# A change to a kernel

A Trainium2 kernel in Tile for eight cores. Each change is traced through the code before it is run; then its result is given, and at the end why.

## The inputs

From the reference program:

~~~python
kernel_name = 'mk_adj_resnorm_d4_adj_r2_e2d566'
~~~

The reference program's inputs, by name, type and shape, before any split over the cores:

~~~text
x: bfloat16 [4096, 128]
adj: bfloat16 [4096, 4096]
L0_gnn_W_in: bfloat16 [128, 128]
L0_gnn_W_out: bfloat16 [128, 128]
L1_gnn_t: bfloat16 [1]
L1_gnn_alpha: bfloat16 [1]
L1_gnn_W: bfloat16 [128, 128]
L1_gnn_b: bfloat16 [128]
L2_gnn_W0: bfloat16 [3, 128, 128]
L2_gnn_b0: bfloat16 [128]
L2_gnn_W1: bfloat16 [3, 128, 128]
L2_gnn_b1: bfloat16 [128]
L3_gnn_beta1: bfloat16 [1]
L3_gnn_beta2: bfloat16 [1]
~~~

## The kernel

This version passes the check below.

~~~python
import heapq
from concourse import mybir
import concourse.bass as bass
from concourse.masks import make_identity
F32 = mybir.dt.float32
BF = mybir.dt.bfloat16
OP = mybir.AluOpType
ACT = mybir.ActivationFunctionType
AX = mybir.AxisListType
NC = 8
N = 4096
R = N // NC
H = 128
NT = R // 128
EPS = 1e-5
SHIFT = 20.0
BETA_MAX = 18.0
PIECE = 0.53
LAND = 1.8
CHUNK = 1.59
FIRST = 1.75
RS_AT = 2.2
def input_shard_spec():
    return {"adj": (("core_a", "core_b", "hbm"), None)}
def kernel(tc, ins, outs):
    nc = tc.nc
    with tc.sbuf_pool(name="persist", bufs=1) as sb, tc.sbuf_pool(name="work", bufs=4) as wk, \
            tc.psum_pool(name="psum", bufs=1) as ps:
        _body(tc, nc, ins, outs, sb, wk, ps)
class Line:
    def __init__(self):
        self.now, self.n, self.heap, self.free = 0.0, 0, [], {}
    def push(self, gen, at, rank=1, want=None, n=None, base=0.0):
        if n is None:
            self.n += 1
            n = self.n
        heapq.heappush(self.heap, (at, rank + base, n, gen, want, base))
    def add(self, gen, after=0.0, base=0.0):
        self.push(gen, self.now + after, base=base)
    def run(self):
        while self.heap:
            self.now, rank, n, gen, want, base = heapq.heappop(self.heap)
            if want:
                free = self.free.get(want[0], 0.0)
                if free > self.now + 1e-6:
                    self.push(gen, free, rank - base, want, n, base)
                    continue
                self.free[want[0]] = self.now + want[1]
            try:
                step = next(gen)
            except StopIteration:
                continue
            if isinstance(step, tuple):
                self.push(gen, self.now, step[2], step[:2], base=base)
            else:
                self.push(gen, self.now + step, base=base)
def on(engine, hop):
    def run(us, issue, wait=True, rank=0):
        yield (engine, us, rank)
        issue()
        if wait:
            yield us + hop
    return run
V, S, T, G = on("V", 0.14), on("S", 0.16), on("T", 0.17), on("G", 0.22)
def _body(tc, nc, ins, outs, sb, wk, ps):
    ps2 = tc.psum_pool(name="psum_small", bufs=1)
    psq = ps2.__enter__()
    adj, x = ins["adj"], ins["x"]
    ve, ac, pe, gp = nc.vector, nc.scalar, nc.tensor, nc.gpsimd
    def acc(name, dt=F32, w=512):
        return ps.tile([128, w], dt, name=name, tag="acc", bufs=4)
    def pq_(name, dt=F32, w=512):
        return psq.tile([128, w], dt, name=name, tag="pq", bufs=3)
    def tp_(name, dt=BF, w=512):
        return psq.tile([128, w], dt, name=name, tag="tp", bufs=1)
    A2 = [sb.tile([128, 2, NT, R], BF, name=f"A{q}") for q in range(NT)]
    A = [A2[c // 2][:, c % 2] for c in range(NC)]
    AT = sb.tile([128, NT, NC, R], BF, name="AT")
    X0 = sb.tile([128, NC, NT, H], BF, name="X0")
    xo = sb.tile([128, NT, H], BF, name="xo")
    ident = sb.tile([128, 128], BF, name="ident")
    make_identity(nc, ident[:])
    Win = sb.tile([128, H], BF, name="Win")
    for c in range(NC):
        rows = adj[:, c * R:(c + 1) * R].rearrange("(p t) j -> p t j", t=NT)
        if c == 0:
            for u in range(NT):
                nc.sync.dma_start(out=A[0][:, u, :], in_=rows[:, u, :])
            pid = nc.scalar.partition_id()
            nc.scalar.dma_start(out=xo[:], in_=x[bass.ds(pid * R, R), :].rearrange("(p t) f -> p t f", t=NT))
            nc.scalar.dma_start(out=Win[:], in_=ins["L0_gnn_W_in"][:, :])
        else:
            nc.sync.dma_start(out=A[c], in_=rows)
    sc = sb.tile([128, 3], BF, name="sc")
    for i, nm in enumerate(["L1_gnn_alpha", "L3_gnn_beta1", "L3_gnn_beta2"]):
        nc.sync.dma_start(out=sc[:, i:i + 1], in_=ins[nm][:].unsqueeze(0).to_broadcast([128, 1]))
    def wload(name, ap):
        w = sb.tile([128, H], BF, name=name)
        nc.sync.dma_start(out=w[:], in_=ap)
        return w
    Wout = wload("Wout", ins["L0_gnn_W_out"][:, :])
    W1n = wload("W1n", ins["L1_gnn_W"][:, :])
    b1bc = wload("b1bc", ins["L1_gnn_b"][:].unsqueeze(0).to_broadcast([128, H]))
    Wc = [[wload(f"Wc{l}{k}", ins[f"L2_gnn_W{l}"][k, :, :]) for k in range(3)] for l in range(2)]
    cb = []
    for l in range(2):
        t = sb.tile([128, H], BF, name=f"cb{l}")
        gp.memset(t[:], 0.0)
        nc.sync.dma_start(out=t[0:1, :], in_=ins[f"L2_gnn_b{l}"][:].unsqueeze(0))
        cb.append(t)
    ones = sb.tile([128, 128], BF, name="ones")
    gp.memset(ones[:], 1.0)
    mhalf = sb.tile([128, 2], F32, name="mhalf")
    gp.memset(mhalf[:], -0.5)
    def gbuf(name):
        return [sb.tile([128, NC, 258], BF, name=f"{name}{q}") for q in range(NT)]
    ga, gb_, gc = (gbuf(n) for n in ("ga", "gb", "gc"))
    G1, G2, GT, GH, GT2 = ([g[:, :, 0:H] for g in l] for l in (ga, gb_, gc, ga, gb_))
    GA = [[g[:] for g in l] for l in (gc, ga)]
    FO = [g[:, :, 0:2 * H].rearrange("p c (t f) -> p c t f", t=2) for g in gb_[:2]]
    PA = sb.tile([128, NC, R], BF, name="PA")
    RA = sb.tile([128, NC, R], BF, name="RA")
    PS = sb.tile([128, NC, 8], BF, name="PS")
    RS = sb.tile([128, NC, 8], BF, name="RS")
    XT = sb.tile([128, NT, 128], BF, name="XT")
    XW = sb.tile([128, NT, H], BF, name="XW")
    XN = [sb.tile([128, NT, 258], BF, name=f"XN{l}") for l in range(2)]
    XB = [sb.tile([128, NT, 128], BF, name=f"XB{l}") for l in range(2)]
    epsrow = sb.tile([128, 2], F32, name="epsrow")
    gp.memset(epsrow[:, 0:1], 0.0)
    gp.memset(epsrow[:, 1:2], EPS)
    for l in range(2):
        gp.memset(XN[l][:, :, 256:258], 1.0)
    nsem = 3 + 4 * 10
    with tc.collective(replica_groups=[list(range(NC))],
                       shared_outs=[g[:] for g in ga + gb_ + gc + [RA, RS, X0]], sems=nsem) as cc:
        semi = iter(cc.sems)
        link = [cc, semi]
        line = Line()
        arrive = {}
        def send(dst, src, key=None):
            if key is not None:
                arrive[key] = line.now + LAND
            cc, semi = link
            s = next(semi)
            inc = cc.remote_dma_broadcast_einops(dst, src, remote_sem=s, repeat="R p f -> S p R f")
            cc.wait_inc(s, inc, acquire=[dst])
        scf = sb.tile([128, 3], F32, name="scf")
        alpha = scf[:, 0:1]
        om_alpha = sb.tile([128, 1], F32, name="om_alpha")
        bh = sb.tile([128, 1], F32, name="bh")
        spare = sb.tile([128, 1], F32, name="spare")
        rs = sb.tile([128, NT, 6], F32, name="rs")
        asum = sb.tile([128, NT, R], F32, name="asum")
        E = mybir.EngineType
        order = tc.manual_schedule(engines={E.PE, E.DVE, E.Activation, E.Pool})
        order.__enter__()
        if True:
            warm = acc("warm")
            ac.activation(spare[:], mhalf[:, 0:1], ACT.Sqrt, scale=-1.0)
            for _ in range(8):
                pe.matmul(warm[:, 0:128], lhsT=ident[:], rhs=ident[:], start=True, stop=True)
            def swap(dst, src):
                t = next(semi)
                n = cc.remote_dma_broadcast_einops(dst[:], src[:], remote_sem=t, rearrange="R p S f -> S p R f")
                cc.wait_inc(t, n, acquire=[dst[:]])
            def x_turned():
                p = pq_("xt", BF)
                for u in range(NT):
                    pe.transpose(p[:, u * 128:(u + 1) * 128], xo[:, u, :], ident[:])
                ac.activation(XT[:], p[:].rearrange("p (t f) -> p t f", t=NT), ACT.Copy)
            def x_times_w():
                p = acc("xw")
                for u in range(NT):
                    pe.matmul(p[:, u * 128:(u + 1) * 128], lhsT=XT[:, u, :], rhs=Win[:], start=True, stop=True)
                ac.activation(XW[:], p[:].rearrange("p (t f) -> p t f", t=NT), ACT.Copy)
            def gather_xw():
                dst = X0[:].rearrange("p c t f -> p c (t f)")
                k = next(semi)
                n = cc.remote_dma_broadcast_einops(dst, XW[:].rearrange("p t f -> p (t f)"), remote_sem=k,
                                                   repeat="R p f -> S p R f")
                cc.wait_inc(k, n, acquire=[X0[:]])
            def column_side(c):
                pp = acc(f"pp{c}")
                for it in range(NT):
                    pe.matmul(pp[:], lhsT=xo[:, it, :], rhs=A[c][:, it, :], start=it == 0, stop=it == NT - 1)
                ac.activation(PA[:, c, 0:R], pp[:], ACT.Copy)
                if c == 4:
                    gather_xw()
                if 4 <= c <= 5:
                    gp.tensor_tensor(asum[:], A[3] if c == 4 else asum[:], A[c], op=OP.add)
                if c == NC - 1:
                    swap(RA, PA)
            pend = [(d, t) for d in (0, 1, 2, 6, 7, None) for t in range(NT)]
            dve = [1.0]
            def arrival(d):
                return 15.4 if d is None else FIRST * (d > 0) + CHUNK * d
            def row_sums(until):
                while pend and dve[0] + 0.3 <= until and max(arrival(pend[0][0]), dve[0]) + 0.3 <= until:
                    d, t = pend.pop(0)
                    dve[0] = max(arrival(d), dve[0]) + 0.34
                    junk = wk.tile([128, R], BF, name="junk", bufs=2)
                    k = 3 if d is None else d if d < 3 else d - 2
                    if d is None and t >= 2:
                        ac.activation(junk[:], asum[:, t, :], ACT.Copy, accum_out=rs[:, t, k:k + 1])
                        continue
                    ve.tensor_scalar(junk[:], (asum if d is None else A[d])[:, t, :], 1.0, None, op0=OP.mult,
                                     op1=OP.add, accum_out=rs[:, t, k:k + 1])
            def transposes(c, at):
                pts = [(tp_ if (2 * c + u) % 4 == 3 else pq_)(f"pt{c}_{u}", BF, 2 * R) for u in range(2)]
                steps = [(t, it) for it in range(NT) for t in range(NT)] if c == 0 else \
                    [(t, it) for t in range(NT) for it in range(NT)]
                for t, it in steps:
                    o = (t % 2) * R + it * 128
                    pe.transpose(pts[t // 2][:, o:o + 128], A[c][:, it, t:R:NT], ident[:])
                for t in range(NT):
                    src = pts[t // 2][:, (t % 2) * R:(t % 2 + 1) * R]
                    csl = PS[:, c, 2 * t:2 * t + 2].bitcast(F32)
                    if t % 2:
                        ac.activation(AT[:, t, c, :], src, ACT.Copy, accum_out=csl)
                    else:
                        row_sums(at + 0.27 * t + 0.4)
                        dve[0] = max(dve[0], at + 0.27 * t + 0.4) + 0.34
                        ve.tensor_scalar(AT[:, t, c, :], src, 1.0, None, op0=OP.mult, op1=OP.add, accum_out=csl)
                if c == NC - 1:
                    swap(RS, PS)
            clock, cols, turned = 2.0, 1, 1
            transposes(0, 0.5)
            column_side(0)
            x_turned()
            clock += 1.35
            while turned < NC:
                if cols < NC and clock >= CHUNK * cols + FIRST:
                    column_side(cols)
                    cols += 1
                elif turned < cols:
                    transposes(turned, clock)
                    turned += 1
                    if turned == 2:
                        x_times_w()
                else:
                    clock += 0.1
                    continue
                clock += 0.86 if clock < 4.8 else 1.05
                if turned == NC - 1:
                    ve.tensor_copy(out=scf[:], in_=sc[:])
                    ve.tensor_scalar(om_alpha[:], scf[:, 0:1], -1.0, 1.0, op0=OP.mult, op1=OP.add)
                    ve.tensor_scalar(bh[:], scf[:, 1:2], float(H) ** -0.5, None, op0=OP.mult)
            row_sums(999.0)
            line.free = {"V": dve[0] - clock + 0.4, "S": 1.5}
            yps = {}
            def l0_mm(it, c):
                if it not in yps:
                    yps[it] = acc(f"yp{it}")
                for q in range(NT):
                    pe.matmul(yps[it][:, 0:128], lhsT=AT[:, q, c, it * 128:(it + 1) * 128], rhs=X0[:, c, q, :],
                              start=(q, c) == (0, 0), stop=(q, c) == (NT - 1, NC - 1))
        dd, rr = (sb.tile([128, 2 * NT], F32, name=n) for n in ("dd", "rr"))
        inv1, od = (sb.tile([128, NT], F32, name=n) for n in ("inv1", "od"))
        deg, rrow, rcol = dd[:, 0:NT], rr[:, 0:NT], rr[:, NT:]
        def ln_stats(v, mv, rank=0):
            st = wk.tile([128, 6], F32, name="st")
            yield from V(0.2, lambda: ve.bn_stats(st[:], v), True, rank)
            yield from V(0.08, lambda: ve.bn_aggr(mv, st[:]), True, rank)
        def layernorm(v, dst, rank=0):
            mv = wk.tile([128, 2], F32, name="mv")
            yield from ln_stats(v, mv[:], rank)
            va = wk.tile([128, 1], F32, name="va")
            rstd = wk.tile([128, 1], F32, name="rstd")
            if rank:
                yield from V(0.07, lambda: ve.tensor_scalar(va[:], mv[:, 1:2], EPS, None, op0=OP.add), True, rank)
                yield from G(0.51, lambda: gp.tensor_tensor(rstd[:], va[:], mhalf[:, 0:1], op=OP.pow))
                yield from G(0.77, lambda: gp.tensor_scalar(dst, v, mv[:, 0:1], rstd[:], op0=OP.subtract, op1=OP.mult))
            else:
                yield from S(0.1, lambda: ac.activation(va[:], mv[:, 1:2], ACT.Sqrt, bias=EPS))
                yield from V(0.07, lambda: ve.reciprocal(rstd[:], va[:]))
                yield from V(0.26, lambda: ve.tensor_scalar(dst, v, mv[:, 0:1], rstd[:], op0=OP.subtract, op1=OP.mult))
        def load_table(fn):
            yield from S(1.5, lambda: ac.activation(spare[:], mhalf[:, 0:1], fn, scale=-1.0), False)
        def transposed(dst, src, scale=None):
            p = tp_("tp", BF, 128)[:, 0:128]
            yield from T(0.07, lambda: pe.transpose(p, src, ident[:]))
            kw = {} if scale is None else {"scale": scale}
            yield from S(0.2, lambda: ac.activation(dst, p, ACT.Copy, **kw))
        X1 = sb.tile([128, NT, H], BF, name="X1")
        X1T = sb.tile([128, NT, 128], BF, name="X1T")
        W1T = sb.tile([128, H], BF, name="W1T")
        big = sb.tile([1, 2], F32, name="big")
        flag = sb.tile([1, 1], mybir.dt.int32, name="flag")
        half = [asum[:, 2 * u:2 * u + 2, :] for u in range(2)]
        yo = XT[:].rearrange("p t f -> p (t f)")
        w0 = sb.tile([128, NT, H], F32, name="w0")
        ready = set()
        def small():
            yield 14.0
            z = wk.tile([128, NT], F32, name="zo")
            u = wk.tile([128, NT], F32, name="uo")
            for op in (lambda: ve.tensor_scalar(od[:], deg, alpha, om_alpha[:], op0=OP.mult, op1=OP.add),
                       lambda: ve.tensor_scalar(z[:], od[:], 0.0, None, op0=OP.is_equal),
                       lambda: ve.tensor_tensor(u[:], od[:], z[:], op=OP.add),
                       lambda: ve.reciprocal(inv1[:], u[:]),
                       lambda: ve.tensor_scalar(z[:], z[:], -1.0, 1.0, op0=OP.mult, op1=OP.add),
                       lambda: ve.tensor_tensor(inv1[:], inv1[:], z[:], op=OP.mult)):
                yield from V(0.08, op)
            yield 10.0
            for op in (lambda: ve.tensor_scalar(big[:], scf[0:1, 1:3], -1.0, None, op0=OP.mult),
                       lambda: ve.tensor_tensor(big[:], big[:], scf[0:1, 1:3], op=OP.max),
                       lambda: ve.tensor_tensor(big[:, 0:1], big[:, 0:1], big[:, 1:2], op=OP.max),
                       lambda: ve.tensor_scalar(flag[:], big[:, 0:1], BETA_MAX, None, op0=OP.is_gt)):
                yield from V(0.08, op)
        def out_side():
            yield RS_AT
            v3 = [RA[:, 2 * k:2 * k + 2, :] for k in range(4)]
            yield from G(2.1, lambda: gp.tensor_tensor(half[1], v3[2], v3[3], op=OP.add), False)
            yield from V(1.1, lambda: ve.tensor_tensor(half[0], v3[0], v3[1], op=OP.add), False)
            yield from V(0.1, lambda: ve.tensor_reduce(deg, rs[:], axis=AX.X, op=OP.add), False)
            yield from V(0.1, lambda: ve.tensor_reduce(dd[:, NT:], RS[:].bitcast(F32).rearrange("p r t -> p t r"),
                                                       axis=AX.X, op=OP.add))
            z, u = (wk.tile([128, 2 * NT], F32, name=n) for n in ("zd", "ud"))
            yield from V(0.07, lambda: ve.tensor_scalar(z[:], dd[:], 0.0, None, op0=OP.is_le))
            yield from V(0.08, lambda: ve.scalar_tensor_tensor(u[:], dd[:], 0.0, z[:], op0=OP.max, op1=OP.add))
            yield from V(0.12, lambda: ve.reciprocal(rr[:], u[:]))
            yield from V(1.1, lambda: ve.tensor_tensor(half[0], half[0], half[1], op=OP.add))
            yield from V(0.55, lambda: ve.tensor_tensor(yo, half[0][:, 0, :], half[0][:, 1, :], op=OP.add))
            for it in range(NT):
                p2 = pq_("p2")[:, 0:128]
                yield from T(0.07, lambda: pe.matmul(p2, lhsT=yo[:, it:R:NT], rhs=Wout[:], start=True, stop=True), False)
                line.add(out_add(it, p2), 0.24)
        def out_add(it, p2):
            yield from V(0.26, lambda: ve.scalar_tensor_tensor(w0[:, it, :], p2, rcol[:, it:it + 1], xo[:, it, :],
                                                               op0=OP.mult, op1=OP.add))
            ready.add(it)
        def l0_main():
            line.add(small())
            line.add(out_side())
            for it in range(NT):
                for c in range(NC):
                    yield from T(PIECE / 2, lambda: l0_mm(it, c), False, 1)
                if it == 1:
                    line.add(transposed(W1T[:], W1n[:]))
                line.add(l0_tail(it, yps[it]), PIECE / 2 + 0.17, 0.1 * it)
            yield from main()
        def l0_tail(it, yp):
            while it not in ready:
                yield 0.05
            v2 = wk.tile([128, H], F32, name="v2")
            yield from V(0.26, lambda: ve.scalar_tensor_tensor(v2[:], yp[:, 0:128], rrow[:, it:it + 1], w0[:, it, :],
                                                               op0=OP.mult, op1=OP.add))
            yield from layernorm(v2[:], X1[:, it, :])
            send(G1[it], X1[:, it, :], ("G1", it))
            yield from transposed(X1T[:, it, :], X1[:, it, :], om_alpha[:])
        def prod(G, key, tag, feat_major, emit, pre=None):
            p = [acc(f"{tag}{it}") for it in range(NT)]
            todo = {it: list(range(NT)) for it in range(NT)}
            while todo:
                pick = [(it, q) for it in todo for q in todo[it] if line.now >= arrive.get((key, q), 1e9)]
                if not pick:
                    yield 0.05
                    continue
                it, q = pick[0]
                first, last = len(todo[it]) == NT, len(todo[it]) == 1
                todo[it].remove(q)
                def some(cs):
                    for c in cs:
                        a = AT[:, q, c, it * 128:(it + 1) * 128]
                        g = G[q][:, c, :]
                        pe.matmul(p[it][:, 0:128], lhsT=g if feat_major else a, rhs=a if feat_major else g,
                                  start=first and c == 0, stop=last and c == NC - 1)
                for c in range(0, NC, 4):
                    yield from T(PIECE / 2, lambda: some(range(c, c + 4)), False, 1)
                if last:
                    del todo[it]
                    line.add(emit(it, p[it], p[it][:, 128:256]), PIECE / 2 + 0.17)
                    if pre:
                        yield from T(0.14, lambda: pre(it, p[it][:, 128:256]), False, 0)
                else:
                    yield PIECE / 2 - 0.1
        X2 = sb.tile([128, NT, H], BF, name="X2")
        X2T = sb.tile([128, NT, 128], BF, name="X2T")
        def pre1(it, pq):
            pe.matmul(pq, lhsT=X1T[:, it, :], rhs=W1T[:], start=True, stop=False)
        def emit1(it, p, pq):
            y = wk.tile([128, 128], BF, name="y1")
            yield from S(0.25, lambda: ac.activation(y[:], p[:, 0:128], ACT.Copy, scale=alpha))
            yield from T(0.07, lambda: pe.matmul(pq, lhsT=y[:], rhs=W1T[:], start=False, stop=True))
            v = wk.tile([128, H], F32, name="v0")
            yield from V(0.26, lambda: ve.scalar_tensor_tensor(v[:], pq, inv1[:, it:it + 1], b1bc[:],
                                                               op0=OP.mult, op1=OP.add))
            v2 = wk.tile([128, H], F32, name="v2")
            yield from V(0.2, lambda: ve.scalar_tensor_tensor(v2[:], v[:], 0.0, X1[:, it, :], op0=OP.max, op1=OP.add))
            yield from layernorm(v2[:], X2[:, it, :])
            send(G2[it], X2[:, it, :], ("G2", it))
            yield from transposed(X2T[:, it, :], X2[:, it, :])
        Hh = sb.tile([128, NT, H], BF, name="Hh")
        HhT = sb.tile([128, NT, 128], BF, name="HhT")
        turned, exped = [], set()
        def cheb(l, Gin, kin, Gt, kt, xT, tail):
            T1 = sb.tile([128, NT, H], BF, name=f"T1_{l}")
            T1T = sb.tile([128, NT, 128], BF, name=f"T1T_{l}")
            def emit_a(it, p, _):
                yield from V(0.26, lambda: ve.tensor_copy(out=T1[:, it, :], in_=p[:, 0:128]))
                send(Gt[it], T1[:, it, :], (kt, it))
                yield from transposed(T1T[:, it, :], T1[:, it, :])
                turned.append(it)
            def pre_b(it, pq):
                pe.matmul(pq, lhsT=ones[:], rhs=cb[l][:], start=True, stop=False)
                pe.matmul(pq, lhsT=xT[:, it, :], rhs=Wc[l][0][:], start=False, stop=False)
                pe.matmul(pq, lhsT=T1T[:, it, :], rhs=Wc[l][1][:], start=False, stop=False)
            def emit_b(it, p, pq):
                t2 = wk.tile([128, 128], BF, name="t2")
                yield from V(0.26, lambda: ve.scalar_tensor_tensor(t2[:], p[:, 0:128], 2.0, xT[:, it, :],
                                                                   op0=OP.mult, op1=OP.subtract))
                yield from T(0.07, lambda: pe.matmul(pq, lhsT=t2[:], rhs=Wc[l][2][:], start=False, stop=True))
                line.add(elu_exp(it, pq, e := wk.tile([128, H], F32, name="ee")), 0.0, 0.1 * it)
                yield from tail(it, pq, e, p)
            def elu_exp(it, pq, e):
                m = wk.tile([128, H], F32, name="em")
                yield from S(0.25, lambda: ac.activation(m[:], pq, ACT.Relu, scale=-1.0), False)
                yield 0.4
                yield from S(0.2, lambda: ac.activation(e[:], m[:], ACT.Exp, scale=-1.0))
                exped.add((l, it))
            yield from prod(Gin, kin, f"ca{l}_", False, emit_a)
            yield from prod(Gt, kt, f"cb{l}_", True, emit_b, pre_b)
        def tail_h(it, pq, e, p):
            r = wk.tile([128, H], F32, name="er")
            yield from V(0.26, lambda: ve.tensor_scalar(r[:], pq, 0.0, -1.0, op0=OP.max, op1=OP.add))
            while (0, it) not in exped:
                yield 0.05
            yield from V(0.25, lambda: ve.tensor_tensor(Hh[:, it, :], e[:], r[:], op=OP.add))
            send(GH[it], Hh[:, it, :], ("GH", it))
            yield from transposed(HhT[:, it, :], Hh[:, it, :])
        mine = {}
        def attn_send(l, it, xn, bank):
            p = bank[:, 256:320].bitcast(BF)
            yield from T(0.07, lambda: pe.transpose(p, xn, ident[:]))
            if l == 0:
                yield from S(0.2, lambda: ac.activation(XN[l][:, it, 0:128], p, ACT.Copy, scale=float(H) ** -0.5), False)
            else:
                yield from V(0.2, lambda: ve.tensor_copy(out=XN[l][:, it, 0:128], in_=p))
            if l == 0:
                yield from S(0.2, lambda: ac.activation(XB[l][:, it, :], p, ACT.Copy, scale=bh[:]), False)
            else:
                yield from V(0.17, lambda: ve.tensor_scalar(XB[l][:, it, :], XN[l][:, it, 0:128], scf[:, 2:3], None,
                                                            op0=OP.mult), False)
            send(GA[l][it][:, :, 0:128], XN[l][:, it, 0:128], (f"GA{l}", it))
            mine[l, it] = line.now + 0.3
        def tail_x3(it, pq, e, p):
            r = wk.tile([128, H], F32, name="er")
            yield from V(0.26, lambda: ve.scalar_tensor_tensor(r[:], pq, 0.0, X2[:, it, :], op0=OP.max, op1=OP.add), False)
            while (1, it) not in exped:
                yield 0.05
            v = wk.tile([128, H], F32, name="v2")
            yield from V(0.2, lambda: ve.tensor_tensor(v[:], r[:], e[:], op=OP.add))
            mv = wk.tile([128, 2], F32, name="mv")
            yield from ln_stats(v[:], mv[:])
            ab = wk.tile([128, 2], F32, name="ab")
            yield from V(0.07, lambda: ve.scalar_tensor_tensor(ab[:], mv[:, 1:2].to_broadcast([128, 2]),
                                                               1e-24 * EPS / H, epsrow[:], op0=OP.max, op1=OP.add))
            rs2 = wk.tile([128, 2], F32, name="rs2")
            yield from G(0.51, lambda: gp.tensor_tensor(rs2[:, 0:1], ab[:, 0:1], mhalf[:, 0:1], op=OP.pow))
            line.add(x3_norm(it, v, mv, ab, rs2))
            xn = wk.tile([128, H], BF, name="xn")
            yield from V(0.26, lambda: ve.tensor_scalar(xn[:], v[:], mv[:, 0:1], rs2[:, 0:1], op0=OP.subtract,
                                                        op1=OP.mult))
            yield from attn_send(0, it, xn[:], p)
        def x3_norm(it, v, mv, ab, rs2):
            yield from G(0.51, lambda: gp.tensor_tensor(rs2[:, 1:2], ab[:, 1:2], mhalf[:, 0:1], op=OP.pow))
            yield from V(0.26, lambda: ve.tensor_scalar(XN[0][:, it, 128:256], v[:], mv[:, 0:1], rs2[:, 1:2],
                                                        op0=OP.subtract, op1=OP.mult))
            send(GA[0][it][:, :, 128:258], XN[0][:, it, 128:258], ("GV0", it))
        def masks():
            for g in range(NC):
                q, c = g // 2, 4 * (g % 2)
                for u in range(0, 4, 2):
                    yield from V(0.35, lambda: ve.tensor_scalar(
                        A[g][:, u:u + 2, :], AT[:, q, c + u:c + u + 2, :], 0.0, 1e-30, op0=OP.is_gt, op1=OP.max),
                        False, 2)
                    yield 1.1
        def main():
            yield from prod(G1, "G1", "a1_", True, emit1, pre1)
            line.add(load_table(ACT.Exp), 3.8)
            line.add(masks(), 2.0)
            yield from cheb(0, G2, "G2", GT, "T1", X2T, tail_h)
            yield from cheb(1, GH, "GH", GT2, "T2", HhT, tail_x3)
            yield from attn((tail_a, tail_b))
        X4 = sb.tile([128, NT, H], BF, name="X4")
        scores = {}
        def score_bank():
            if not scores:
                ps2.__exit__(None, None, None)
                scores["ctx"] = tc.psum_pool(name="psum_scores", bufs=1, reuse_waits="tile")
                scores["pool"] = scores["ctx"].__enter__()
            return scores["pool"]
        def attn(tails):
            po, Ps, done = {}, {}, {}
            todo = [(l, it, q) for l in range(2) for it in range(NT) for q in range(NT)]
            total, groups = len(todo), []
            count = {}
            def score(s_, cs, l, it, q):
                for c in cs:
                    pe.matmul(s_[:, c, :], lhsT=GA[l][q][:, c, 0:128], rhs=XB[l][:, it, :], start=True, stop=True)
                return s_
            def soft(n, s_):
                l, it, q = groups[n]
                e = wk.tile([128, NC, 128], BF, name="e", bufs=3)
                P = wk.tile([128, NC, 128], BF, name="P", bufs=4)
                parts = 2 if n >= total - 2 else 1
                for u in range(parts):
                    k = slice(NC // parts * u, NC // parts * (u + 1))
                    yield from S(0.905 if parts == 1 else 0.48, lambda: ac.activation(
                        e[:, k, :], s_[:, k, :], ACT.Exp, bias=-SHIFT), False, 1)
                    if u == parts - 1:
                        done[n] = line.now + 0.95 / parts
                    yield 1.05 if parts == 1 else 0.63
                    b = slice(u, u + 1) if parts == 2 else slice(0, 2)
                    four = [t[:].rearrange("p (b k) i -> p b k i", b=2)[:, b] for t in (P, e)]
                    yield from V(0.61 / parts, lambda: ve.tensor_tensor(
                        four[0], four[1], A2[q][:, b, :, 128 * it:128 * (it + 1)], op=OP.min), u == parts - 1)
                Ps[n] = P
                if n == total - 1:
                    line.add(load_table(ACT.Sqrt))
            def pv(n, cs):
                l, it, q = groups[n]
                k = count[l, it] = count.get((l, it), 0) + (0 in cs)
                if k == 1 and 0 in cs:
                    po[l, it] = acc(f"po{l}_{it}")
                for c in cs:
                    pe.matmul(po[l, it][:, 0:129], lhsT=Ps[n][:, c, :], rhs=GA[l][q][:, c, 128:257],
                              start=k == 1 and c == 0, stop=k == NT and c == NC - 1)
            def may_score(l, it, q):
                if len(turned) < 2 * NT:
                    return False
                n = len(groups) - 2
                need = [mine.get((l, it), 1e9), arrive.get((f"GA{l}", q), 1e9), done.get(n, 1e9) if n >= 0 else 0.0]
                return line.now >= max(need)
            nv = 0
            while nv < total:
                n = len(groups)
                ready = [g for g in todo if may_score(*g)] if n - nv < 4 else []
                if ready:
                    todo.remove(ready[0])
                    groups.append(ready[0])
                    s_ = score_bank().tile([128, NC, 128], F32, name="s", tag="s", bufs=2)
                    for c in range(0, NC, 4):
                        yield from T(PIECE / 2, lambda: score(s_, range(c, c + 4), *ready[0]), False, 1)
                    line.add(soft(n, s_), PIECE / 2 + 0.17)
                elif nv in Ps:
                    for c in range(0, NC, 4):
                        yield from T(PIECE / 2, lambda: pv(nv, range(c, c + 4)), False, 1)
                    l, it, q = groups[nv]
                    nv += 1
                    if count[l, it] == NT:
                        line.add(tails[l](it, po[l, it]), PIECE / 2 + 0.17)
                else:
                    yield 0.05
        def tail_a(it, p):
            rz = wk.tile([128, 1], F32, name="rz")
            yield from V(0.07, lambda: ve.reciprocal(rz[:], p[:, 128:129]))
            z = wk.tile([128, H], F32, name="ya")
            yield from V(0.2, lambda: ve.tensor_scalar(z[:], p[:, 0:128], rz[:], None, op0=OP.mult))
            y = XN[1][:, it, 128:256]
            yield from V(0.2, lambda: ve.scalar_tensor_tensor(y, z[:], 0.3, z[:], op0=OP.mult, op1=OP.max))
            sq = wk.tile([128, H], F32, name="sq")
            ss = wk.tile([128, 2], F32, name="ss")
            yield from V(0.26, lambda: ve.scalar_tensor_tensor(sq[:], y, 1.0, y, op0=OP.mult, op1=OP.mult,
                                                               accum_out=ss[:, 0:1]), False)
            send(GA[1][it][:, :, 128:258], XN[1][:, it, 128:258], ("GV1", it))
            yield 0.4
            yield from V(0.07, lambda: ve.tensor_scalar(ss[:, 1:2], ss[:, 0:1], 1e-24, None, op0=OP.max))
            rn = wk.tile([128, 1], F32, name="rn")
            yield from G(0.51, lambda: gp.tensor_tensor(rn[:], ss[:, 1:2], mhalf[:, 0:1], op=OP.pow))
            xn = wk.tile([128, H], BF, name="xn")
            yield from V(0.17, lambda: ve.tensor_scalar(xn[:], y, rn[:], None, op0=OP.mult))
            yield from attn_send(1, it, xn[:], p)
        def tail_b(it, p):
            rz = wk.tile([128, 1], F32, name="rz")
            yield from V(0.07, lambda: ve.reciprocal(rz[:], p[:, 128:129]), False)
            y = wk.tile([128, H], F32, name="ya")
            z = wk.tile([128, H], F32, name="yz")
            v2 = wk.tile([128, H], F32, name="v2")
            rank = 0 if it == NT - 1 else 2
            yield from S(0.25, lambda: ac.activation(z[:], p[:, 0:128], ACT.Relu, scale=0.7))
            yield from V(0.26, lambda: ve.scalar_tensor_tensor(y[:], p[:, 0:128], 0.3, z[:], op0=OP.mult, op1=OP.add),
                         True, rank)
            yield from V(0.2, lambda: ve.scalar_tensor_tensor(v2[:], y[:], rz[:], XN[0][:, it, 128:256],
                                                              op0=OP.mult, op1=OP.add), True, rank)
            yield from layernorm(v2[:], X4[:, it, :], rank)
            h, u = divmod(it, 2)
            send(FO[h][:, :, u, :], X4[:, it, :])
            us = slice(0, 2) if h == 0 else slice(u, u + 1)
            if h == 1 or u == 1:
                nc.sync.dma_start(
                    out=outs[0].rearrange("(c p t) f -> p c t f", c=NC, t=NT)[:, :, 2 * h + us.start:2 * h + us.stop, :],
                    in_=FO[h][:, :, us, :])
        line.add(l0_main())
        line.run()
        order.__exit__(None, None, None)
        pss, ps3 = scores["pool"], scores["ctx"]
    def row_max_attn(l, tail):
        S = AT[:, 0:2].rearrange("p q c i -> p (q c i)").bitcast(F32)
        P = X0[:].rearrange("p c t f -> p (c t f)")
        for it in range(NT):
            for g in range(NC):
                q, c = g // 2, 4 * (g % 2)
                s_ = acc("rs")
                pe.matmul(s_[:], lhsT=XN[l][:, it, 0:128], rhs=GA[l][q][:, c:c + 4, 0:128], start=True, stop=True)
                mt = pss.tile([128, 4, 128], BF, name="mt", tag="s", bufs=2)
                for k in range(4):
                    pe.transpose(mt[:, k, :], A[g][:, k, it * 128:(it + 1) * 128], ident[:])
                sg = S[:, g * R:(g + 1) * R]
                m = wk.tile([128, R], F32, name="P", bufs=4)
                ve.tensor_scalar(m[:], mt[:].rearrange("p k i -> p (k i)"), 0.5, None, op0=OP.is_gt)
                ve.scalar_tensor_tensor(sg, s_[:], scf[:, 1 + l:2 + l], m[:], op0=OP.mult, op1=OP.mult)
                ve.tensor_scalar(m[:], m[:], 1e9, -1e9, op0=OP.mult, op1=OP.add)
                ve.tensor_tensor(sg, sg, m[:], op=OP.add)
            nmx = wk.tile([128, 1], F32, name="ss")
            ve.tensor_reduce(nmx[:], S, axis=AX.X, op=OP.max)
            ve.tensor_scalar(nmx[:], nmx[:], -1.0, None, op0=OP.mult)
            ac.activation(P, S, ACT.Exp, bias=nmx[:])
            po = acc("rpo")
            for g in range(NC):
                q, c = g // 2, 4 * (g % 2)
                pt = pss.tile([128, R], BF, name="rpt", tag="s", bufs=2)
                for k in range(4):
                    j = g * R + k * 128
                    pe.transpose(pt[:, k * 128:(k + 1) * 128], P[:, j:j + 128], ident[:])
                ve.tensor_copy(out=PA[:, g, 0:R], in_=pt[:])
                for k in range(4):
                    pe.matmul(po[:, 0:129], lhsT=PA[:, g, k * 128:(k + 1) * 128], rhs=GA[l][q][:, c + k, 128:257],
                              start=g == 0 and k == 0, stop=g == 7 and k == 3)
            for _ in tail(it, po):
                pass
    redo = nc.values_load(flag[0:1, 0:1], min_val=0, max_val=1)
    with tc.If(redo > 0):
        with tc.collective(replica_groups=[list(range(NC))], shared_outs=[g[:] for g in ga + gb_[:2]], sems=12) as cc2:
            link[:] = [cc2, iter(cc2.sems)]
            row_max_attn(0, tail_a)
            row_max_attn(1, tail_b)
    ps3.__exit__(None, None, None)
~~~

## The check

Each version is built for the chip and then run in the instruction-level simulator with its race detector on. The run must end, and the outputs must be finite and agree with the reference within bounds. A version can fail by a data race, a semaphore race, a deadlock, NaN or inf, wrong values, a read of memory that it has not written, or a refusal by the build. The simulator fills memory that was never written with NaN and refuses most reads of bytes that still belong to an earlier tile. Tile gives a tile its slot at its first write; tiles of one tag take their slots in the order in which the code first writes them, while other ready work may be reordered; a deadlock over slots is found when the kernel is built. The race detector takes semaphore waits and drains, with what follows from them, as order. Queue order serves between TensorE's matmuls and transposes, except in the row-tile case below; on another engine it does not order a compute instruction's write after an earlier compute instruction's read, whatever the distance. It also counts as data races, when nothing orders them, two engines on one PSUM bank and 32-partition quadrant, reads included; two matmuls from different row tiles of one tiling mode into one bank and quadrant; and two Pool instructions in which different Q7 cores both read or both write the same 16 partitions, the cores being counted from each operand's start partition. A wait on an engine's compute instruction covers its earlier compute instructions. Most reads of SBUF or PSUM bytes last written under another tensor's name are refused, padding included.

## Change 1, to the kernel above

~~~diff
--- before.py
+++ after.py
@@ -287,12 +287,11 @@
         W1T = sb.tile([128, H], BF, name="W1T")
         big = sb.tile([1, 2], F32, name="big")
         flag = sb.tile([1, 1], mybir.dt.int32, name="flag")
-        half = [asum[:, 2 * u:2 * u + 2, :] for u in range(2)]
         yo = XT[:].rearrange("p t f -> p (t f)")
         w0 = sb.tile([128, NT, H], F32, name="w0")
         ready = set()
         def small():
-            yield 14.0
+            yield 7.0
             z = wk.tile([128, NT], F32, name="zo")
             u = wk.tile([128, NT], F32, name="uo")
             for op in (lambda: ve.tensor_scalar(od[:], deg, alpha, om_alpha[:], op0=OP.mult, op1=OP.add),
@@ -310,18 +309,16 @@
                 yield from V(0.08, op)
         def out_side():
             yield RS_AT
-            v3 = [RA[:, 2 * k:2 * k + 2, :] for k in range(4)]
-            yield from G(2.1, lambda: gp.tensor_tensor(half[1], v3[2], v3[3], op=OP.add), False)
-            yield from V(1.1, lambda: ve.tensor_tensor(half[0], v3[0], v3[1], op=OP.add), False)
+            z, u = (wk.tile([128, 2 * NT], F32, name=n) for n in ("zd", "ud"))
+            yield from V(1.15, lambda: ve.tensor_tensor(RA[:, 0:4], RA[:, 0:4], RA[:, 4:8], op=OP.add), False)
             yield from V(0.1, lambda: ve.tensor_reduce(deg, rs[:], axis=AX.X, op=OP.add), False)
             yield from V(0.1, lambda: ve.tensor_reduce(dd[:, NT:], RS[:].bitcast(F32).rearrange("p r t -> p t r"),
-                                                       axis=AX.X, op=OP.add))
-            z, u = (wk.tile([128, 2 * NT], F32, name=n) for n in ("zd", "ud"))
+                                                       axis=AX.X, op=OP.add), False)
+            yield from V(0.62, lambda: ve.tensor_tensor(RA[:, 0:2], RA[:, 0:2], RA[:, 2:4], op=OP.add), False)
             yield from V(0.07, lambda: ve.tensor_scalar(z[:], dd[:], 0.0, None, op0=OP.is_le))
+            yield from V(0.35, lambda: ve.tensor_tensor(yo, RA[:, 0], RA[:, 1], op=OP.add), False)
             yield from V(0.08, lambda: ve.scalar_tensor_tensor(u[:], dd[:], 0.0, z[:], op0=OP.max, op1=OP.add))
-            yield from V(0.12, lambda: ve.reciprocal(rr[:], u[:]))
-            yield from V(1.1, lambda: ve.tensor_tensor(half[0], half[0], half[1], op=OP.add))
-            yield from V(0.55, lambda: ve.tensor_tensor(yo, half[0][:, 0, :], half[0][:, 1, :], op=OP.add))
+            yield from V(0.12, lambda: ve.reciprocal(rr[:], u[:]), False)
             for it in range(NT):
                 p2 = pq_("p2")[:, 0:128]
                 yield from T(0.07, lambda: pe.matmul(p2, lhsT=yo[:, it:R:NT], rhs=Wout[:], start=True, stop=True), False)
~~~

### Trace

1. The hunks, in order.
 - Hunk 1 removes `half`, the two fp32 views of `asum`, and changes the first delay in `small()` from 14.0 to 7.0 (touches `deg`, `od`, `inv1`, wk tags `zo`, `uo`).
 - Hunk 2, `out_side`: the tile() calls of `zd` and `ud` move up. The Pool add and three VectorE adds over `half` go. Three bf16 VectorE adds come in: `RA[:, 0:4] += RA[:, 4:8]`, `RA[:, 0:2] += RA[:, 2:4]`, and `yo = RA[:, 0] + RA[:, 1]`. The `dd[:, NT:]` reduce and the `rr` reciprocal become `False` (no modelled wait). No semaphore, PSUM tag or send is edited.

2. Is `half` still named anywhere? Its uses were `half[0]` and `half[1]` in `out_side`, all replaced. `mhalf` is another tile. `asum` itself stays, written by Pool in `column_side` for c = 4 and 5 and read by `row_sums` through `rs`. No dangling name remains.

3. Shapes and legality. `RA` is [128, 8, 512] bf16. `RA[:, 0:4]` and `RA[:, 4:8]` are [128, 4, 512]; the second add has [128, 2, 512] on all three operands; `RA[:, 0]` is [128, 512], matching `yo`, which is `XT` [128, 4, 128] flattened to 512. Partition starts are all 0, so both SBUF inputs are in one quadrant. Per partition, `RA[:, 4:8]` starts at byte 4096 and `RA[:, 2:4]` at 2048, both aligned. An elementwise add with bf16 output is not an accumulation; `Hh` is already produced by a `tensor_tensor` add into bf16. The operands are legal.

4. Does the in-place add overlap badly? Output and first input are identical access patterns, so element i is written only after it is read. The Trainium skill's VectorE page warns of partly overlapping operands in 2x_2P, where the second port runs half a tensor ahead; it also states `tensor_tensor` has no 2-port mode. The other input is disjoint from the output: blocks 4-7 against 0-3, then 2-3 against 0-1. No shifted overlap exists.

5. Does the sum include all eight sources once? After the first add, block k holds k + (k+4) for k = 0..3. After the second, block 0 holds 0,4,2,6 and block 1 holds 1,5,3,7. The third adds these: eight pieces, each once.

6. Who writes `RA`, and can a peer write it after the local add? The only remote write is `swap(RA, PA)`, run once at `c == NC - 1`, with `cc.wait_inc(t, n, acquire=[dst[:]])` for the full count. The local write follows that acquire through the tile's dependency. No later `send` targets `RA`; the destinations are ga, gb_, gc and `X0`. The second collective lists only `ga + gb_[:2]`. `RA` has no reader after `yo`. So a local write into this shared buffer meets no remote write, and every byte was written by the swap before being read.

7. Are the three chained adds ordered on VectorE? Each reads bytes the previous one wrote. The skill says the DRAIN after every VectorE op does not make a same-engine read after a write safe; a wait or an explicit drain is needed. The `False` flag in `V` only omits `yield us + hop` in the Python timing model; it emits nothing. The dependencies come from tile accesses, for which Tile generates the waits. Add 2 writes blocks 0-1, written by add 1, and reads 2-3 from add 1, so its wait covers add 1's reads too. The same holds for `rr` read by `out_add` and for `dd` read by `is_le`. Issue order inside one generator is code order, so each write precedes its read.

8. What went with the removed Pool add? It read blocks 4-7 and wrote `asum[:, 2:4]`, consumed only by the removed VectorE add. The wait of VectorE on Pool goes with its consumer. `asum` is now read-only after the row sums, so a write-after-read obligation disappears too.

9. Does `small()` at 7.0 still come after the write of `deg`? Running the clock loop: 3.35, 4.21, 5.07, 6.12, 7.17, 8.22, 9.27, 10.32, 11.37, 12.42, 13.47, 14.52, 15.57, 16.62, 17.67. The last transposes set `dve[0]` to at least 17.9, and the leftover row sums add 0.34 each; the total VectorE load is at most 40 entries. Even several leftovers put `line.free["V"]` near 1 to 3.5. `out_side` starts at 2.2, its first add takes 1.15, so `deg` is issued by roughly 4.7 and `small()` first reads it at 7.0. Entries of equal rank are taken by time, so the earlier one cannot be passed.

10. Is `inv1` written before `emit1` reads it? Six operations at about 0.22 end near 8.4. The l0 matmuls alone take 32 × 0.265 = 8.5, and `prod` then needs `G1` arrivals at send + 1.8. `inv1` is earlier than before and in time.

11. Could earlier p2 matmuls deadlock over slots? `pq` has three slots for four `p2` tiles. Issues fall 0.07 apart with `out_add` 0.24 after each, as the loop is unaltered; the fourth matmul waits for `out_add(0)`. That VectorE instruction waits for matmul 0 and for earlier VectorE work: the adds, `rr`, row sums. None of that needs the fourth matmul or a later TensorE instruction. `yo` waits for `x_times_w` to finish reading `XT`, issued long before. No cycle. `l0_tail` polls `ready`, which now fills earlier, so `yp` slots free no later in structure.

12. `zd` and `ud` are made sooner but take slots at first write, the `is_le` and the `scalar_tensor_tensor`. Each is a single-use tag.

13. Numerics. Two extra bf16 roundings occur where fp32 partials stood; the final rounding into `yo` existed already, and `PA` was bf16. Each is about 2^-9 relative to partial sums, then the product is scaled by `rcol` and added to `xo` before a layernorm. The relative effect on the neighbour mean is under a percent, comparable with existing roundings. The exact bounds are not printed.

14. Weighing: nothing certain or likely to fail was found. The riskiest new access is the local write into shared `RA`, closed by the acquire on the only swap; the remaining doubt is bf16 tolerance. The forecast is a pass.

Verdict before the run: it passes the check (chance of passing: 87 in 100).

### Result

The version passed the check.

## Why change 1 passed

A near version read memory that it had not written, or went out of bounds:

~~~text
concourse.bass_interp.WorkerFailure: Worker process crashed during simulation: 1 (exit code 1), 4 (exit code 1), 5 (exit code 1), 6 (exit code 1), 7 (exit code 1), 8 (exit code 1)
Worker 1 raised RuntimeError: Attempt to read data for sbuf tensor inv1_511 (id: 84) accessed memory that's uninitialized
(The other workers' errors are in this exception's `raised`, and on stderr.)
~~~

From that version to this one:

~~~diff
--- before.py
+++ after.py
@@ -292,5 +292,5 @@
         ready = set()
         def small():
-            yield 14.0
+            yield 7.0
             z = wk.tile([128, NT], F32, name="zo")
             u = wk.tile([128, NT], F32, name="uo")
~~~

The place most exposed is the order in which `inv1` is written and read. `V(...)` issues an instruction when the Python `line` reaches it, and a read emitted before the first write has no writer to depend on. `emit1` reads `inv1[:, it:it + 1]` at whatever time `prod` reaches it; only the delay in `small()` places the writes.

`yield 7.0` keeps them early: six operations of 0.08 plus a 0.14 hop end near 8.3 if VectorE is free. Before `emit1`, 32 pieces of 0.265 take 8.48, and `LAND` adds 1.8 after the last send. `deg`, which `small()` reads, is issued near 4.7 even if VectorE starts as late as 3.5.

The near version differs only in `yield 14.0`, and its message names `inv1_511` as uninitialized. There the six operations of `small()` start at 14.0, and the fourth, the first to write `inv1`, comes no earlier than 14.66. Outside `small()` only `emit1` reads `inv1`, so the message means that a read in `emit1` was issued before that write. The kernel before the change passed with 14.0. Its `out_side` booked 3.22 on VectorE with six hops, against 2.59 with two now, which likely put its reads later; its times are not run.

The in-place adds on `RA` hold through `acquire=[dst[:]]` on its only swap and tracked tile dependencies. That emission order decides comes from the code and the message.

On a chip. No chip run of this version is shown, and a pass in the simulator leaves that open.

The trace in hindsight. No step that the verdict rests on is false. Step 6's list of destinations leaves out `RS`, which `swap(RS, PS)` fills after the swap of `RA`; that does not touch `RA`, so its conclusion stands. Steps 9 and 10 decided it: `deg` precedes 7.0, and `inv1` is "in time" at about 8.32 against l0's 8.48 plus a landing of 1.8. Step 10 did not test what 14.0 would now do; the near run shows that it fails. Step 9's "near 1 to 3.5" is an estimate of the leftover row sums, not a count. Step 13 left the bf16 tolerance open because the bounds are not printed; the pass settles it for the test's inputs.

To carry over. When a change shortens one chain in a hand-timed issue order, re-time every fixed delay that places a write against its first reader, since a read issued first has no writer to wait for.
